# Cross-attention stage: double-buffered output tile with its store to x2 issued one round later

A Trainium2 kernel in raw Bass, reviewed for correctness before it was run.

## The reference

~~~python
import numpy as np
import jax
import jax.numpy as jnp
def _softmax(x, axis=-1):
    return jax.nn.softmax(x, axis=axis)
def _gelu(x):
    return jax.nn.gelu(x, approximate=True)
def _silu(x):
    return jax.nn.silu(x)
def _sigmoid(x):
    return jax.nn.sigmoid(x)
def _layernorm(x, axis=-1, eps=1e-05):
    m = jnp.mean(x, axis=axis, keepdims=True)
    v = jnp.var(x, axis=axis, keepdims=True)
    return (x - m) / jnp.sqrt(v + eps)
def _scatter_add(tgt, idx, src, axis=0):
    return tgt.at[idx].add(src)
def _segment_sum(src, seg, n):
    return jax.ops.segment_sum(src, seg, n)
kernel_name = 'mk_decoder_postln_d1_seqx_r8_846ae0'
def setup_inputs(seed: int=0):
    np.random.seed(seed)
    _w = jnp.asarray
    def _rec_inputs():
        import jax
        import jax.numpy as jnp
        _rk = jax.random.key(seed)
        x = 7.22e-05 + 1 * jax.random.normal(jax.random.fold_in(_rk, 1), (64, 64, 256), jnp.float32)
        _lenS = 64 - jax.random.randint(jax.random.fold_in(_rk, 7), (64,), 0, max(1, 64 // 4) + 1, jnp.int32)
        _lenS2 = 64 - jax.random.randint(jax.random.fold_in(_rk, 8), (64,), 0, max(1, 64 // 4) + 1, jnp.int32)
        _ctx_1024P = jax.random.normal(jax.random.fold_in(_rk, 11), (64, 16, 128), jnp.float32)
        _ctx_1024c = jax.random.dirichlet(jax.random.fold_in(_rk, 511), 0.3 * jnp.ones((16,), jnp.float32), (64, 64))
        _ctx_1024t = jnp.einsum('bsk,bkd->bsd', _ctx_1024c, _ctx_1024P)
        _ctx_1024t = _ctx_1024t * jax.lax.rsqrt(jnp.mean(jnp.square(_ctx_1024t)) + 1e-12) * 0.953939
        ctx_1024 = -1.39393e-06 + 0.999914 * (_ctx_1024t + 0.3 * jax.random.normal(jax.random.fold_in(_rk, 611), (64, 64, 128), jnp.float32))
        fside_BxSx2_0 = jax.random.uniform(jax.random.fold_in(_rk, 12), (64, 64, 2), jnp.float32, 0.0, 0.999707)
        return (x, ctx_1024, fside_BxSx2_0)
    x, ctx_1024, fside_BxSx2_0 = _rec_inputs()
    def _L0_attn_setup():
        import jax, jax.numpy as jnp
        import numpy as np
        DIM = 256
        D_STATE = 128
        D_CONV = 4
        N_HEADS = 48
        N_GROUPS = 1
        D_HEAD = 64
        D_INNER = N_HEADS * D_HEAD
        EPS = 1e-05
        RES_MULT = 1.0
        SEQ = 128
        BATCH = 1
        def _rms(x, w, eps=EPS):
            return x * jax.lax.rsqrt(jnp.mean(x * x, axis=-1, keepdims=True) + eps) * w
        def _forward(x, norm_w, in_proj_w, conv_w, conv_b, dt_bias, A_log, D_param, inner_norm_w, out_proj_w, conv_state, ssm_state):
            b, s, _ = x.shape
            xn = _rms(x, norm_w)
            proj = xn @ in_proj_w.T
            gn = N_GROUPS * D_STATE
            z, xc, B, C, dt = jnp.split(proj, [D_INNER, 2 * D_INNER, 2 * D_INNER + gn, 2 * D_INNER + 2 * gn], axis=-1)
            xc = jnp.moveaxis(xc, 1, 2)
            xp = jnp.concatenate([jnp.broadcast_to(conv_state, (b, D_INNER, D_CONV - 1)), xc], axis=-1)
            conv_out = conv_b[None, :, None] + sum((conv_w[None, :, k, None] * xp[:, :, k:k + s] for k in range(D_CONV)))
            xc = jax.nn.silu(conv_out)
            x_ssm = jnp.moveaxis(xc, 1, 2).reshape(b, s, N_HEADS, D_HEAD)
            hpg = N_HEADS // N_GROUPS
            B = jnp.repeat(B.reshape(b, s, N_GROUPS, D_STATE), hpg, axis=2)
            C = jnp.repeat(C.reshape(b, s, N_GROUPS, D_STATE), hpg, axis=2)
            dt = jax.nn.softplus(dt + dt_bias)
            A = -jnp.exp(A_log)
            h0 = jnp.broadcast_to(ssm_state, (b, N_HEADS, D_STATE, D_HEAD))
            def step(h, ins):
                x_t, B_t, C_t, dt_t = ins
                dA = jnp.exp(A * dt_t)[..., None, None]
                h = dA * h + B_t[..., :, None] * x_t[..., None, :]
                y_t = jnp.einsum('bhnp,bhn->bhp', h, C_t) + D_param[None, :, None] * x_t
                return (h, y_t)
            _, ys = jax.lax.scan(step, h0, (jnp.moveaxis(x_ssm, 1, 0), jnp.moveaxis(B, 1, 0), jnp.moveaxis(C, 1, 0), jnp.moveaxis(dt, 1, 0)))
            y = jnp.moveaxis(ys, 0, 1).reshape(b, s, D_INNER)
            y = _rms(y, inner_norm_w)
            y = y * jax.nn.silu(z)
            out = y @ out_proj_w.T
            return x + out * RES_MULT
        key = jax.random.key(seed)
        ks = jax.random.split(key, 12)
        d_in_proj = 2 * D_INNER + 2 * N_GROUPS * D_STATE + N_HEADS
        return {'x': jax.random.normal(ks[0], (BATCH, SEQ, DIM), jnp.float32), 'norm_w': jnp.ones((DIM,), jnp.float32), 'in_proj_w': 0.02 * jax.random.normal(ks[1], (d_in_proj, DIM), jnp.float32), 'conv_w': 0.02 * jax.random.normal(ks[2], (D_INNER, D_CONV), jnp.float32), 'conv_b': 0.01 * jax.random.normal(ks[3], (D_INNER,), jnp.float32), 'dt_bias': 0.1 * jax.random.normal(ks[4], (N_HEADS,), jnp.float32), 'A_log': 0.1 * jax.random.normal(ks[5], (N_HEADS,), jnp.float32), 'D_param': 0.1 * jax.random.normal(ks[6], (N_HEADS,), jnp.float32), 'inner_norm_w': jnp.ones((D_INNER,), jnp.float32), 'out_proj_w': 0.02 * jax.random.normal(ks[7], (DIM, D_INNER), jnp.float32), 'conv_state': jnp.zeros((1, D_INNER, D_CONV - 1), jnp.float32), 'ssm_state': jnp.zeros((1, N_HEADS, D_STATE, D_HEAD), jnp.float32)}
    _L0_attn_all = _L0_attn_setup()
    _L0_attn_in = {k: v for k, v in _L0_attn_all.items() if k in ('norm_w', 'in_proj_w', 'conv_w', 'conv_b', 'dt_bias', 'A_log', 'D_param', 'inner_norm_w', 'out_proj_w', 'conv_state', 'ssm_state')}
    del _L0_attn_all
    def _L0_xattn_setup():
        import jax, jax.numpy as jnp
        import numpy as np
        DIM = 256
        CTX_DIM = 128
        N_HEADS = 32
        HEAD_DIM = DIM // N_HEADS
        POS_DIM = 2
        B, N, CTXN = (2, 256, 256)
        ROPE_BASE = 10000.0
        def apply_axial_rope(x, pos):
            b, n, h, d = x.shape
            p = pos.shape[-1]
            dpa = d // p
            half = dpa // 2
            freqs = ROPE_BASE ** (-jnp.arange(half, dtype=x.dtype) / half)
            ang = pos[..., :, None] * freqs
            cos = jnp.cos(ang)[:, :, None, :, :]
            sin = jnp.sin(ang)[:, :, None, :, :]
            xr = x.reshape(b, n, h, p, half, 2)
            x1, x2 = (xr[..., 0], xr[..., 1])
            out = jnp.stack([x1 * cos - x2 * sin, x1 * sin + x2 * cos], axis=-1)
            return out.reshape(b, n, h, d)
        key = jax.random.key(seed)
        ks = jax.random.split(key, 8)
        x = jax.random.normal(ks[0], (B, N, DIM), jnp.float32)
        ctx = jax.random.normal(ks[1], (B, CTXN, CTX_DIM), jnp.float32)
        pos_map = jax.random.uniform(ks[2], (B, N, POS_DIM), jnp.float32)
        ctx_pos_map = jax.random.uniform(ks[3], (B, CTXN, POS_DIM), jnp.float32)
        Wq = jax.random.normal(ks[4], (DIM, DIM), jnp.float32) / np.sqrt(DIM)
        Wkv = jax.random.normal(ks[5], (CTX_DIM, 2 * DIM), jnp.float32) / np.sqrt(CTX_DIM)
        Wout = jax.random.normal(ks[6], (DIM, DIM), jnp.float32) / np.sqrt(DIM)
        bout = jnp.zeros((DIM,), jnp.float32)
        return {'x': x, 'ctx': ctx, 'pos_map': pos_map, 'ctx_pos_map': ctx_pos_map, 'Wq': Wq, 'Wkv': Wkv, 'Wout': Wout, 'bout': bout}
    _L0_xattn_all = _L0_xattn_setup()
    _L0_xattn_in = {k: v for k, v in _L0_xattn_all.items() if k in ('Wq', 'Wkv', 'Wout', 'bout')}
    del _L0_xattn_all
    def _L0_ffn_setup():
        import jax, jax.numpy as jnp
        import numpy as np
        DIM = 256
        HID = 704
        ZERO_POINT = 128.0
        def _qlinear(x, wq, scale):
            W = (wq.astype(jnp.float32) - ZERO_POINT) * scale[:, None]
            return jnp.einsum('bsd,hd->bsh', x, W)
        key = jax.random.key(seed)
        ks = jax.random.split(key, 7)
        B, S = (4, 256)
        sg = jax.random.uniform(ks[1], (HID,)) * (0.02 / np.sqrt(DIM)) + 0.0001
        su = jax.random.uniform(ks[3], (HID,)) * (0.02 / np.sqrt(DIM)) + 0.0001
        sd = jax.random.uniform(ks[5], (DIM,)) * (0.02 / np.sqrt(HID)) + 0.0001
        return {'x': jax.random.normal(ks[0], (B, S, DIM), dtype=jnp.float32), 'wq_gate': jax.random.randint(ks[2], (HID, DIM), 0, 32, dtype=jnp.int32), 's_gate': sg, 'wq_up': jax.random.randint(ks[4], (HID, DIM), 0, 32, dtype=jnp.int32), 's_up': su, 'wq_down': jax.random.randint(ks[6], (DIM, HID), 0, 32, dtype=jnp.int32), 's_down': sd}
    _L0_ffn_all = _L0_ffn_setup()
    _L0_ffn_in = {k: v for k, v in _L0_ffn_all.items() if k in ('wq_gate', 's_gate', 'wq_up', 's_up', 'wq_down', 's_down')}
    del _L0_ffn_all
    return {'x': x, 'ctx_1024': ctx_1024, 'fside_BxSx2_0': fside_BxSx2_0, 'L0_attn_norm_w': _L0_attn_in['norm_w'], 'L0_attn_in_proj_w': _L0_attn_in['in_proj_w'], 'L0_attn_conv_w': _L0_attn_in['conv_w'], 'L0_attn_conv_b': _L0_attn_in['conv_b'], 'L0_attn_dt_bias': _L0_attn_in['dt_bias'], 'L0_attn_A_log': _L0_attn_in['A_log'], 'L0_attn_D_param': _L0_attn_in['D_param'], 'L0_attn_inner_norm_w': _L0_attn_in['inner_norm_w'], 'L0_attn_out_proj_w': _L0_attn_in['out_proj_w'], 'L0_attn_conv_state': _L0_attn_in['conv_state'], 'L0_attn_ssm_state': _L0_attn_in['ssm_state'], 'L0_xattn_Wq': _L0_xattn_in['Wq'], 'L0_xattn_Wkv': _L0_xattn_in['Wkv'], 'L0_xattn_Wout': _L0_xattn_in['Wout'], 'L0_xattn_bout': _L0_xattn_in['bout'], 'L0_ffn_wq_gate': _L0_ffn_in['wq_gate'], 'L0_ffn_s_gate': _L0_ffn_in['s_gate'], 'L0_ffn_wq_up': _L0_ffn_in['wq_up'], 'L0_ffn_s_up': _L0_ffn_in['s_up'], 'L0_ffn_wq_down': _L0_ffn_in['wq_down'], 'L0_ffn_s_down': _L0_ffn_in['s_down']}
def reference(x, ctx_1024, fside_BxSx2_0, L0_attn_norm_w, L0_attn_in_proj_w, L0_attn_conv_w, L0_attn_conv_b, L0_attn_dt_bias, L0_attn_A_log, L0_attn_D_param, L0_attn_inner_norm_w, L0_attn_out_proj_w, L0_attn_conv_state, L0_attn_ssm_state, L0_xattn_Wq, L0_xattn_Wkv, L0_xattn_Wout, L0_xattn_bout, L0_ffn_wq_gate, L0_ffn_s_gate, L0_ffn_wq_up, L0_ffn_s_up, L0_ffn_wq_down, L0_ffn_s_down):
    import jax
    import jax.numpy as jnp
    def _L0_attn_ref(x, norm_w, in_proj_w, conv_w, conv_b, dt_bias, A_log, D_param, inner_norm_w, out_proj_w, conv_state, ssm_state):
        import jax, jax.numpy as jnp
        import numpy as np
        DIM = 256
        D_STATE = 128
        D_CONV = 4
        N_HEADS = 48
        N_GROUPS = 1
        D_HEAD = 64
        D_INNER = N_HEADS * D_HEAD
        EPS = 1e-05
        RES_MULT = 1.0
        SEQ = 128
        BATCH = 1
        def _rms(x, w, eps=EPS):
            return x * jax.lax.rsqrt(jnp.mean(x * x, axis=-1, keepdims=True) + eps) * w
        def _forward(x, norm_w, in_proj_w, conv_w, conv_b, dt_bias, A_log, D_param, inner_norm_w, out_proj_w, conv_state, ssm_state):
            b, s, _ = x.shape
            xn = _rms(x, norm_w)
            proj = xn @ in_proj_w.T
            gn = N_GROUPS * D_STATE
            z, xc, B, C, dt = jnp.split(proj, [D_INNER, 2 * D_INNER, 2 * D_INNER + gn, 2 * D_INNER + 2 * gn], axis=-1)
            xc = jnp.moveaxis(xc, 1, 2)
            xp = jnp.concatenate([jnp.broadcast_to(conv_state, (b, D_INNER, D_CONV - 1)), xc], axis=-1)
            conv_out = conv_b[None, :, None] + sum((conv_w[None, :, k, None] * xp[:, :, k:k + s] for k in range(D_CONV)))
            xc = jax.nn.silu(conv_out)
            x_ssm = jnp.moveaxis(xc, 1, 2).reshape(b, s, N_HEADS, D_HEAD)
            hpg = N_HEADS // N_GROUPS
            B = jnp.repeat(B.reshape(b, s, N_GROUPS, D_STATE), hpg, axis=2)
            C = jnp.repeat(C.reshape(b, s, N_GROUPS, D_STATE), hpg, axis=2)
            dt = jax.nn.softplus(dt + dt_bias)
            A = -jnp.exp(A_log)
            h0 = jnp.broadcast_to(ssm_state, (b, N_HEADS, D_STATE, D_HEAD))
            def step(h, ins):
                x_t, B_t, C_t, dt_t = ins
                dA = jnp.exp(A * dt_t)[..., None, None]
                h = dA * h + B_t[..., :, None] * x_t[..., None, :]
                y_t = jnp.einsum('bhnp,bhn->bhp', h, C_t) + D_param[None, :, None] * x_t
                return (h, y_t)
            _, ys = jax.lax.scan(step, h0, (jnp.moveaxis(x_ssm, 1, 0), jnp.moveaxis(B, 1, 0), jnp.moveaxis(C, 1, 0), jnp.moveaxis(dt, 1, 0)))
            y = jnp.moveaxis(ys, 0, 1).reshape(b, s, D_INNER)
            y = _rms(y, inner_norm_w)
            y = y * jax.nn.silu(z)
            out = y @ out_proj_w.T
            return x + out * RES_MULT
        return _forward(x, norm_w, in_proj_w, conv_w, conv_b, dt_bias, A_log, D_param, inner_norm_w, out_proj_w, conv_state, ssm_state)
    def _L0_xattn_ref(x, ctx, pos_map, ctx_pos_map, Wq, Wkv, Wout, bout):
        import jax, jax.numpy as jnp
        import numpy as np
        DIM = 256
        CTX_DIM = 128
        N_HEADS = 32
        HEAD_DIM = DIM // N_HEADS
        POS_DIM = 2
        B, N, CTXN = (2, 256, 256)
        ROPE_BASE = 10000.0
        def apply_axial_rope(x, pos):
            b, n, h, d = x.shape
            p = pos.shape[-1]
            dpa = d // p
            half = dpa // 2
            freqs = ROPE_BASE ** (-jnp.arange(half, dtype=x.dtype) / half)
            ang = pos[..., :, None] * freqs
            cos = jnp.cos(ang)[:, :, None, :, :]
            sin = jnp.sin(ang)[:, :, None, :, :]
            xr = x.reshape(b, n, h, p, half, 2)
            x1, x2 = (xr[..., 0], xr[..., 1])
            out = jnp.stack([x1 * cos - x2 * sin, x1 * sin + x2 * cos], axis=-1)
            return out.reshape(b, n, h, d)
        b, n, _ = x.shape
        ctx_n = ctx.shape[1]
        q = (x @ Wq).reshape(b, n, N_HEADS, HEAD_DIM)
        k, v = jnp.split(ctx @ Wkv, 2, axis=-1)
        k = k.reshape(b, ctx_n, N_HEADS, HEAD_DIM)
        v = v.reshape(b, ctx_n, N_HEADS, HEAD_DIM)
        q = apply_axial_rope(q, pos_map)
        k = apply_axial_rope(k, ctx_pos_map)
        scale = 1.0 / np.sqrt(HEAD_DIM).astype(np.float32)
        logits = jnp.einsum('bqhd,bkhd->bhqk', q, k) * scale
        w = jax.nn.softmax(logits, axis=-1)
        attn = jnp.einsum('bhqk,bkhd->bqhd', w, v)
        attn = attn.reshape(b, n, N_HEADS * HEAD_DIM)
        return attn @ Wout + bout
    def _L0_ffn_ref(x, wq_gate, s_gate, wq_up, s_up, wq_down, s_down):
        import jax, jax.numpy as jnp
        import numpy as np
        DIM = 256
        HID = 704
        ZERO_POINT = 128.0
        def _qlinear(x, wq, scale):
            W = (wq.astype(jnp.float32) - ZERO_POINT) * scale[:, None]
            return jnp.einsum('bsd,hd->bsh', x, W)
        gate = _qlinear(x, wq_gate, s_gate)
        gate = jax.nn.silu(gate)
        up = _qlinear(x, wq_up, s_up)
        return _qlinear(gate * up, wq_down, s_down)
    x = _layernorm(x + _L0_attn_ref(x, L0_attn_norm_w, L0_attn_in_proj_w, L0_attn_conv_w, L0_attn_conv_b, L0_attn_dt_bias, L0_attn_A_log, L0_attn_D_param, L0_attn_inner_norm_w, L0_attn_out_proj_w, L0_attn_conv_state, L0_attn_ssm_state), axis=-1)
    x = _layernorm(x + _L0_xattn_ref(x, ctx_1024, fside_BxSx2_0, fside_BxSx2_0, L0_xattn_Wq, L0_xattn_Wkv, L0_xattn_Wout, L0_xattn_bout), axis=-1)
    x = _layernorm(x + _L0_ffn_ref(x, L0_ffn_wq_gate, L0_ffn_s_gate, L0_ffn_wq_up, L0_ffn_s_up, L0_ffn_wq_down, L0_ffn_s_down), axis=-1)
    return x
_drawn_inputs = setup_inputs
def setup_inputs(seed=0):
    import zlib
    import numpy as np
    out = dict(_drawn_inputs(seed))
    spreads = {'L0_attn_norm_w': (1.0, 0.2),
     'L0_attn_inner_norm_w': (1.0, 0.6),
     'L0_attn_conv_state': (0.0, 0.8),
     'L0_attn_ssm_state': (0.0, 0.1),
     'L0_xattn_bout': (0.0, 0.1)}
    factors = {'L0_attn_dt_bias': 8.0,
     'L0_attn_A_log': 6.158,
     'L0_attn_D_param': 5.247,
     'L0_ffn_s_gate': 8.0,
     'L0_ffn_s_up': 8.0,
     'L0_ffn_s_down': 8.0}
    for name, (base, spread) in spreads.items():
        noise = np.random.default_rng([zlib.crc32(name.encode()), seed]).standard_normal(out[name].shape)
        drawn = base * np.exp(spread * noise) if base else spread * noise
        out[name] = jnp.asarray(drawn.astype(out[name].dtype))
    for name, factor in factors.items():
        out[name] = (out[name] * factor).astype(out[name].dtype)
    return out
~~~

## The kernel before

This version passed the check below.

Parts that the change does not touch are left out, as marked.

~~~python
import concourse.bass as bass
from concourse import mybir
from contextlib import ExitStack
F32 = mybir.dt.float32
F32R = mybir.dt.float32r
I32 = mybir.dt.int32
ALU = mybir.AluOpType
ACT = mybir.ActivationFunctionType
AX = mybir.AxisListType
P = 128
SEQS, S, D = 64, 64, 256
TOKENS = SEQS * S
KT = D // P
GT = 512
GROUPS = TOKENS // GT
TILES = GT // P
HEADS, HP, N = 48, 64, 128
INNER = HEADS * HP
PAIRS = HEADS // 2
TAPS = 4
BATCH = 3
RMS_EPS = 1e-5
LN_EPS = 1e-5
R_MOV, R_STA = 4, 16
R_ALL = R_MOV + R_STA + S
C_W, C_CB, C_IW, C_CS, C_EDGE, C_N = 0, 4, 5, 6, 9, 12
ROW_DMAS = 16
LN_STEPS = 8 + 2 * TILES
CONST_STEPS = 2 + 9 + 1 + 4 + 1
AUX = 2 * N + HEADS
def pools(nc, ctx):
    def sb(name, shape, dt=F32):
        return ctx.enter_context(nc.sbuf_tensor(name, shape, dt))
    def ps(name, shape=(P, 512)):
        return ctx.enter_context(nc.psum_tensor(name, list(shape), F32))
    def sem(name):
        return ctx.enter_context(nc.semaphore(name))
# ... lines 38 to 43 left out
def setup_weights(nc, pair_w, pair_split):
    cols = pair_w.shape[2]
    with ExitStack() as ctx:
# ... lines 47 to 76 left out
        def _(dve):
            for k in range(PAIRS):
                q = k % 2
                dve.wait_ge(hi_done, k + 1)
                dve.tensor_tensor(hl[:, q, 1, :], raw[:, q, :], hl[:, q, 0, :].bitcast(F32),
                                  ALU.subtract).then_inc(lo_done, 1)
def mixer(nc, x, pair_split, aux_w, dt_par, chan_par, d_rows, norm_w, wout, x1,
          mov_rows, sta_rows, ec_rows,
# ... lines 85 to 87 left out
    with ExitStack() as ctx:
# ... lines 89 to 140 left out
        ry = sb("ry", [P, TILES])
        r1 = xs
        st6 = sb("st6", [P, TILES, 6])
        mv = sb("mv", [P, TILES, 3])
        rl = sb("rl", [P, TILES])
        xo = sb("xo", [P, TILES, D])
        b_xc, b_z, b_ch, b_ec, b_xt, b_y = (ps(f"bank_{n}") for n in ("xc", "z", "ch", "ec", "xt", "y"))
        b_out = [ps("bank_out0"), ps("bank_out1")]
# ... lines 149 to 157 left out
        def _(sp):
# ... lines 159 to 164 left out
            with sp.Fori(0, GROUPS) as g:
                sp.wait_ge(s["ln_a"], LN_STEPS * g)
                sp.dma_start(xa[:], xg[bass.ds(g, 1)].squeeze(0)).then_inc(s["x_in"], 16)
                sp.wait_ge(s["cum_hl"], 2 * (g + 1))
                for hl in range(2):
# ... lines 170 to 190 left out
                def stage(k, q, free):
                    if free:
                        sp.wait_ge(s["pe_ec"], g * PAIRS + k - 1)
                    sp.dma_start(wst[:, q].bitcast(F32), pair_split[bass.ds(k, 1)].squeeze(0)).then_inc(s[f"wst{q}"], 16)
                    sp.dma_start(ecr[:, q].bitcast(F32), ec_rows[bass.ds(k, 1)].rearrange("k l h t -> (k l h) t")
                                 ).then_inc(s[f"wst{q}"], 16)
                sp.wait_ge(s["pe_ec"], g * PAIRS)
# ... lines 198 to 202 left out
                sp.wait_ge(s["ln_done"], TILES * (g + 1))
                sp.dma_start(x1g[bass.ds(g, 1)].squeeze(0), xo[:]).then_inc(s["out_st"], 16)
            sp.wait_ge(s["out_st"], 16 * GROUPS)
        @block.gpsimd
        def _(pool):
# ... lines 208 to 211 left out
            with pool.Fori(0, GROUPS) as g:
                def gdk(k, q, first):
# ... lines 214 to 218 left out
                    pool.tensor_tensor(gd[:, q], spread(g_sb[:], 2, 2), spread(
                        dd[:, bass.ds(k, 1)].squeeze(1), 1, TILES), ALU.add).then_inc(s["pool_gd"], 1)
                def mk(k, q, first):
                    pool.wait_ge(s["pool_gd"], g * PAIRS + k + 1)
                    pool.wait_ge(s["exp_done"], (g + 1) * PAIRS)
                    if not first:
                        pool.wait_ge(s["pe_intra"], g * PAIRS + k - 1)
                    pool.tensor_tensor(mb[S:P, q, :, :, S:P], e_sb[S:P, bass.ds(k, 1)].squeeze(1),
                                       gd[S:P, q], ALU.mult).then_inc(s["pool_m"], 1)
                last_pair = PAIRS - 1
# ... lines 229 to 253 left out
                pool.wait_ge(s["var_done"], g + 1)
                pool.tensor_tensor(rl[:], rl[:], mhalf[:], ALU.pow).then_inc(s["pool_pow"], 1)
        @block.scalar
        def _(act):
# ... lines 258 to 260 left out
            with act.Fori(0, GROUPS) as g:
# ... lines 262 to 282 left out
                def conv0(k, q, first):
                    act.wait_ge(s["pe_xc"], g * PAIRS + k + 1)
                    if not first:
                        act.wait_ge(s["pe_xt"], g * PAIRS + k - 1)
                    pk = par[:, bass.ds(k, 1)].squeeze(1)
                    act.activation(acc[:, q], b_xc[:], ACT.Identity, scale=pk[:, 3:4],
                                   bias=pk[:, C_CB:C_CB + 1]).then_inc(s["act_conv"], 1)
# ... lines 290 to 321 left out
        def _(dve):
            dve.wait_ge(s["con_act"], 2)
            n_con = [0]
            def const(ins):
                ins.then_inc(s["con"], 1)
                n_con[0] += 1
                dve.wait_ge(s["con"], n_con[0])
            const(dve.tensor_tensor(aux_lo[:], aux_raw, aux_hi[:].bitcast(F32), ALU.subtract))
            const(dve.tensor_scalar(a_neg[:], a_neg[:], -1.0, None, ALU.mult))
            for t in range(TAPS - 1):
# ... lines 332 to 342 left out
            with dve.Fori(0, GROUPS) as g:
# ... lines 344 to 349 left out
                for kt, bank in ((0, b_xc), (1, b_z)):
                    dve.scalar_tensor_tensor(xl[:, kt], bank[:], norm_c[:, kt:kt + 1], xh[:, kt].bitcast(F32),
                                             ALU.mult, ALU.subtract).then_inc(s["xl_done"], 1)
                dve.wait_ge(s["aux_done"], 3 * (g + 1))
                dve.tensor_scalar(dv[:, 0], b_ch[0:HEADS, :], dtp[:, 0:1], None, ALU.add).then_inc(s["v_done"], 1)
                dve.wait_ge(s["bc_act"], 2 * (g + 1))
                dve.tensor_copy(ch[:], c_sb[:]).then_inc(s["cc_done"], 1)
                dve.wait_ge(s["cc_done"], 2 * g + 1)
                dve.tensor_tensor(cl[:], c_sb[:], ch[:].bitcast(F32), ALU.subtract).then_inc(s["cc_done"], 1)
                dve.wait_ge(s["sp_act"], 3 * (g + 1))
                dve.scalar_tensor_tensor(dv[:, 1], dv[:, 0], 0.0, dv[:, 1], ALU.max, ALU.add).then_inc(s["dt_dve"], 1)
# ... lines 361 to 367 left out
                dve.wait_ge(s["cum_hl"], 2 * g + 1)
                dve.tensor_tensor(rowsr[:, 1], cum[:], rowsr[:, 0].bitcast(F32), ALU.subtract).then_inc(s["cum_hl"], 1)
                dve.wait_ge(s["ec_act"], g + 1)
                dve.tensor_copy(rowsr[:, 2], ecs).then_inc(s["ec_hl"], 1)
                dve.wait_ge(s["ec_hl"], 2 * g + 1)
                dve.tensor_tensor(rowsr[:, 3], ecs, rowsr[:, 2].bitcast(F32), ALU.subtract).then_inc(s["ec_hl"], 1)
                dve.wait_ge(s["g_pe"], g + 1)
                for half in range(2):
# ... lines 376 to 380 left out
                def tap(k, q, j):
# ... lines 382 to 386 left out
                    else:
                        dve.wait_ge(s["dve_tap"], TAPS * n + j - 1)
                    w = par[:, bass.ds(k, 1)].squeeze(1)[:, TAPS - 1 - j:TAPS - j]
                    dve.scalar_tensor_tensor(a3[:, :, j:S], x3[:, :, 0:S - j], w, a3[:, :, j:S],
                                             ALU.mult, ALU.add).then_inc(s["dve_tap"], 1)
                def front(k, q):
                    a3 = acc[:, q].rearrange("p (b s) -> p b s", s=S)[:, :, 0:TAPS - 1]
                    dve.wait_ge(s["dve_tap"], TAPS * (g * PAIRS + k) + TAPS - 1)
                    dve.tensor_tensor(a3, a3, spread(par[:, bass.ds(k, 1)].squeeze(1)[:, C_EDGE:C_N], 1, 2 * TILES),
                                      ALU.add).then_inc(s["dve_tap"], 1)
                def init_term(k, q):
# ... lines 398 to 401 left out
                def decay_mat(k, q, first):
                    n = g * PAIRS + k
                    dve.wait_ge(s["pool_gd"], n + 1)
                    if not first:
                        dve.wait_ge(s["pe_intra"], n - 1)
                    dve.tensor_tensor(mb[0:S, q, :, :, 0:S], e_sb[0:S, bass.ds(k, 1)].squeeze(1), gd[0:S, q],
                                      ALU.mult).then_inc(s["dve_m"], 1)
                def add_init(k, q, first):
# ... lines 410 to 415 left out
                def gate(k, q, first):
# ... lines 417 to 419 left out
                    if not first:
                        dve.wait_ge(s["pe_out"], n - 1)
                    dve.scalar_tensor_tensor(yz[:, q], y[:, q], par[:, bass.ds(k, 1)].squeeze(1)[:, C_IW:C_IW + 1],
                                             sz[:, q], ALU.mult, ALU.mult).then_inc(s["dve_gate"], 1)
                tap(0, 0, 1)
# ... lines 425 to 459 left out
                upto()
                step(dve.tensor_scalar(r1[:], xa[:], 2.0, None, ALU.mult))
                upto()
                dve.wait_ge(s["pool_pow"], 3 * g + 2)
                for t in range(TILES):
                    step(dve.scalar_tensor_tensor(r1[:, t], b_out[t // 2][:, (t % 2) * D:(t % 2) * D + D],
                                                  ry[:, t:t + 1], r1[:, t], ALU.mult, ALU.add))
                upto()
                for t in range(TILES):
                    step(dve.bn_stats(st6[:, t], r1[:, t]))
                upto()
                step(dve.tensor_tensor(mv[:, :, 0], st6[:, :, 1], st6[:, :, 4], ALU.add))
                step(dve.tensor_tensor(mv[:, :, 1], st6[:, :, 1], st6[:, :, 4], ALU.subtract))
                step(dve.tensor_tensor(mv[:, :, 2], st6[:, :, 2], st6[:, :, 5], ALU.add))
                upto()
                step(dve.tensor_scalar(mv[:, :, 0], mv[:, :, 0], 0.5, None, ALU.mult))
                step(dve.tensor_tensor(mv[:, :, 1], mv[:, :, 1], mv[:, :, 1], ALU.mult))
                step(dve.tensor_scalar(mv[:, :, 2], mv[:, :, 2], 1.0 / D, LN_EPS, ALU.mult, ALU.add))
                upto()
                dve.scalar_tensor_tensor(rl[:], mv[:, :, 1], 0.25, mv[:, :, 2], ALU.mult, ALU.add
                                         ).then_inc(s["var_done"], 1)
                dve.wait_ge(s["pool_pow"], 3 * g + 3)
                dve.wait_ge(s["out_st"], 16 * g)
                for t in range(TILES):
                    dve.tensor_scalar(xo[:, t], r1[:, t], mv[:, t, 0:1], rl[:, t:t + 1], ALU.subtract,
                                      ALU.mult).then_inc(s["ln_done"], 1)
                assert la == LN_STEPS
        @block.tensor
        def _(pe):
# ... lines 489 to 498 left out
            with pe.Fori(0, GROUPS) as g:
# ... lines 500 to 563 left out
                def out_proj(k, q, start=False, stop=False):
                    pe.wait_ge(s["dve_gate"], g * PAIRS + k + 1)
                    for t in range(TILES):
                        last = pe.matmul(b_out[t // 2][:, (t % 2) * D:(t % 2) * D + D], yz[:, q, t * P:(t + 1) * P],
                                         wo[:, bass.ds(k, 1)].squeeze(1), start=start and t % 2 == 0, stop=stop,
                                         skip_group_check=True)
                    last.then_inc(s["pe_out"], 1)
# ... lines 571 to 577 left out
                    to_tokens(k, q)
                step(0, 0, 0, age=0)
                step(1, 0, 1, age=1)
                step(2, 1, 0, age=2)
                step(3, 1, 1, age=3)
                with pe.Fori(2, PAIRS // 2) as j:
                    step(2 * j, j, 0, age=4)
                    step(2 * j + 1, j, 1, age=5)
                intra(PAIRS - 1, 1)
                out_proj(PAIRS - 2, 0)
                out_proj(PAIRS - 1, 1, stop=True)
                pe.wait_ge(s["pool_sq"], (g + 1) * PAIRS)
                pe.wait_ge(s["dve_yadd"], (g + 1) * PAIRS)
                for t in range(TILES):
                    last = pe.matmul(b_y[:, t:t + 1], ssq[:, t * P:(t + 1) * P], ones[:], start=True, stop=True)
                last.then_inc(s["sum_pe"], 1)
X_HEADS, XD, CTX = 32, 8, 128
CT = D // P
NT = TOKENS // P
PEEL = 4
LN_T = 6
PI2 = 6.283185307179586
PI2_HI = 6.28125
PI2_LO = PI2 - PI2_HI
ROUND = 12582912.0
def cross(nc, x1, ctx_in, pos, wq, wkv, wout, bout, x2, k_ident, k_freq, k_heads, k_ones4):
    x1t = x1.rearrange("(t p) d -> t p d", p=P)
    ctt = ctx_in.rearrange("(t p) d -> t p d", p=P)
    x2t = x2.rearrange("(t p) d -> t p d", p=P)
    with ExitStack() as ctx:
        sb, ps, sem = pools(nc, ctx)
        ident = sb("c_ident", [P, P])
        freq = sb("c_freq", [P, 2])
        heads4 = sb("c_heads4", [P, 4, S])
        ones4 = sb("c_ones4", [P, P])
        mhalf = sb("c_mhalf", [P, 1])
        wq_s = sb("c_wq", [P, KT, D])
        wkv_s = sb("c_wkv", [P, 2 * D])
        wo_s = sb("c_wo", [P, CT, D])
        bo_s = sb("c_bo", [P, D])
        pos_s = sb("c_pos", [P, NT, 2])
        ang = sb("c_ang", [P, NT, 4])
        tmp = sb("c_tmp", [P, NT, 4])
        red = sb("c_red", [P, NT, 4])
        trig = sb("c_trig", [P, 3, NT, 4])
        xin = sb("c_xin", [P, 2, D])
        cin = sb("c_cin", [P, 2, CTX])
        xT = sb("c_xT", [P, 2, 3 * P])
        cdup = sb("c_cdup", [P, 2, 2, 2, S])
        rt = sb("c_rt", [P, 2, 2 * X_HEADS, 4, 2])
        ru = sb("c_ru", [P, 2, 2 * X_HEADS, 4, 2])
        rqk = sb("c_rqk", [P, 2, 2 * D])
        qT = sb("c_qT", [P, 2, CT, P])
        kbd = sb("c_kbd", [P, 2, 2 * CT, 4, S])
        v4 = sb("c_v4", [P, 2, 2, 8, 2, S])
        xb = sb("c_xb", [P, 2, D])
        mx = sb("c_mx", [P, 4, 8])
        pr = sb("c_pr", [P, 4, 8, S])
        pT = sb("c_pT", [P, 4, 4, P])
        rec = sb("c_rec", [P, CT * P])
        aT = sb("c_aT", [P, CT * P])
        r1 = sb("c_r1", [P, D])
        st6 = sb("c_st6", [P, 6])
        mv = sb("c_mv", [P, 3])
        rl = sb("c_rl", [P, 1])
        xo = sb("c_xo", [P, D])
        b_s = [ps(f"c_bank_s{i}") for i in range(4)]
        b_tx, b_qk, b_v, b_t = (ps(f"c_bank_{n}") for n in ("tx", "qk", "v", "t"))
        names = ("par fill trig_dve trig_act in0 in1 t_x act_x act_cd p_qk p_v ropet ropeu ropeu2 rope2 p_t act_q kbd v4 xb "
                 "p_s mx sub ex p_pt pt_act pt_dve p_pv rec at p_out ln lnb var pw xo out").split()
        s = {n: sem("c_" + n) for n in names}
        block = ctx.enter_context(nc.Block())
        def rounds(eng, body):
            for i in range(PEEL):
                body(i, i, i % 2, True, i >= 1, i >= 2)
            with eng.Fori(PEEL // 2, NT // 2) as j:
                for q in range(2):
                    body(PEEL, 2 * j + q, q, True, True, True)
            body(PEEL, NT, 0, False, True, True)
            body(PEEL, NT + 1, 1, False, False, True)
        @block.sync
        def _(sp):
            for dst, src in ((ident[:], k_ident), (freq[:], k_freq), (heads4[:], k_heads), (ones4[:], k_ones4),
                             (wq_s[:], wq.rearrange("(k p) n -> p k n", p=P)), (wkv_s[:], wkv),
                             (wo_s[:], wout.rearrange("(k p) n -> p k n", p=P)),
                             (bo_s[:], bout.partition_broadcast(P)),
                             (pos_s[:], pos.rearrange("(t p) a -> p t a", p=P))):
                sp.dma_start(dst, src).then_inc(s["par"], 16)
            def body(r, i, q, a, b, c):
                if a:
                    if r >= 2:
                        sp.wait_ge(s["t_x"], i - 1)
                        sp.wait_ge(s["xb"], i - 1)
                    sp.dma_start(xin[:, q], x1t[bass.ds(i, 1)].squeeze(0)).then_inc(s[f"in{q}"], 16)
                    sp.dma_start(cin[:, q], ctt[bass.ds(i, 1)].squeeze(0)).then_inc(s[f"in{q}"], 16)
                if c:
                    sp.wait_ge(s["xo"], i - 1)
                    sp.dma_start(x2t[bass.ds(i - 2, 1)].squeeze(0), xo[:]).then_inc(s["out"], 16)
            rounds(sp, body)
            sp.wait_ge(s["out"], 16 * NT)
        @block.gpsimd
        def _(pool):
            pool.memset(v4[:], 0.0).then_inc(s["fill"], 1)
            pool.memset(mhalf[:], -0.5).then_inc(s["fill"], 1)
            pool.wait_ge(s["fill"], 2)
            pool.wait_ge(s["par"], 16 * 9)
            def body(r, i, q, a, b, c):
                if a:
                    pool.wait_ge(s["ropet"], i + 1)
                    pool.wait_ge(s["ropeu"], 2 * (i + 1))
                    if r >= 2:
                        pool.wait_ge(s["p_t"], i - 1)
                    pool.tensor_tensor(rqk[:, q], rt[:, q].rearrange("p h a b -> p (h a b)"),
                                       ru[:, q].rearrange("p h a b -> p (h a b)"), ALU.add).then_inc(s["rope2"], 1)
                if c:
                    pool.wait_ge(s["var"], i - 1)
                    pool.tensor_tensor(rl[:], rl[:], mhalf[:], ALU.pow).then_inc(s["pw"], 1)
                if a:
                    pool.wait_ge(s[f"in{q}"], 16 * (i - q) + 32)
                    if r >= 2:
                        pool.wait_ge(s["ln"], LN_T * (i - 2) + 1)
                    pool.tensor_tensor(xb[:, q], xin[:, q], bo_s[:], ALU.add).then_inc(s["xb"], 1)
            rounds(pool, body)
        @block.scalar
        def _(act):
            act.wait_ge(s["trig_dve"], TRIG_STEPS)
            act.activation(trig[:, 1], ang[:], ACT.Sin).then_inc(s["trig_act"], 1)
            act.activation(trig[:, 0], red[:], ACT.Sin).then_inc(s["trig_act"], 1)
            def body(r, i, q, a, b, c):
                if a:
                    act.wait_ge(s["t_x"], i + 1)
                    if r >= 2:
                        act.wait_ge(s["p_v"], i - 1)
                    act.activation(xT[:, q], b_tx[:, 0:3 * P], ACT.Copy).then_inc(s["act_x"], 1)
                    act.activation(cdup[:, q], spread(b_tx[:, 2 * P:3 * P].rearrange("p (b k) -> p b k", b=2), 2, 2),
                                   ACT.Copy).then_inc(s["act_cd"], 1)
                if b:
                    n = i - 1
                    for r4 in range(4):
                        act.wait_ge(s["sub"], 4 * n + r4 + 1)
                        act.activation(pr[:, r4], pr[:, r4], ACT.Exp, scale=XD ** -0.5).then_inc(s["ex"], 1)
                    for r4 in range(2):
                        act.wait_ge(s["p_pt"], 4 * n + r4 + 1)
                        if r4 == 0 and r >= 2:
                            act.wait_ge(s["p_pv"], n)
                        act.activation(pT[:, r4], b_s[r4][:].rearrange("p (n t) -> p n t", t=P),
                                       ACT.Copy).then_inc(s["pt_act"], 1)
                if a:
                    act.wait_ge(s["kbd"], i + 1)
                    if r >= 2:
                        act.wait_ge(s["p_s"], 4 * (i - 1))
                    act.activation(qT[:, q], b_t[:, 0:CT * P].rearrange("p (c t) -> p c t", c=CT),
                                   ACT.Copy).then_inc(s["act_q"], 1)
            rounds(act, body)
        @block.vector
        def _(dve):
            n_trig = [0]
            def trig_step(ins):
                ins.then_inc(s["trig_dve"], 1)
                n_trig[0] += 1
                dve.wait_ge(s["trig_dve"], n_trig[0])
            dve.wait_ge(s["par"], 16 * 9)
            trig_step(dve.tensor_tensor(ang[:].rearrange("p t (a f) -> p (t a) f", f=2),
                                        spread(pos_s[:].rearrange("p t a -> p (t a)"), 2, 2),
                                        spread(freq[:], 1, NT * 2), ALU.mult))
            trig_step(dve.tensor_scalar(red[:], ang[:], PI2 / 4, None, ALU.add))
            for a in (ang, red):
                trig_step(dve.tensor_scalar(tmp[:], a[:], 1.0 / PI2, ROUND, ALU.mult, ALU.add))
                trig_step(dve.tensor_scalar(tmp[:], tmp[:], -ROUND, None, ALU.add))
                for part in (PI2_HI, PI2_LO):
                    trig_step(dve.scalar_tensor_tensor(a[:], tmp[:], -part, a[:], ALU.mult, ALU.add))
            dve.wait_ge(s["trig_act"], 2)
            dve.tensor_scalar(trig[:, 2], trig[:, 1], -1.0, None, ALU.mult).then_inc(s["trig_dve"], 1)
            dve.wait_ge(s["trig_dve"], n_trig[0] + 1)
            assert n_trig[0] == TRIG_STEPS
            def rope(r, i, q):
                qk = b_qk[:].rearrange("p (h a b) -> p h a b", a=4, b=2)
                tr = [trig[:, n, bass.ds(i, 1)].squeeze(1) for n in range(3)]
                dve.wait_ge(s["p_qk"], i + 1)
                if r >= 2:
                    dve.wait_ge(s["rope2"], i - 1)
                dve.tensor_tensor(rt[:, q], qk, spread(spread(tr[0], 2, 2), 1, 2 * X_HEADS),
                                  ALU.mult).then_inc(s["ropet"], 1)
                for half, t3 in ((0, tr[2]), (1, tr[1])):
                    dve.tensor_tensor(ru[:, q, :, :, half], qk[:, :, :, 1 - half], spread(t3, 1, 2 * X_HEADS),
                                      ALU.mult).then_inc(s["ropeu"], 1)
            def values(r, i, q):
                dve.wait_ge(s["p_v"], i + 1)
                if r >= 2:
                    dve.wait_ge(s["p_pv"], i - 1)
                for b in range(2):
                    for hp in range(2):
                        h = slice(hp * S, hp * S + S)
                        dve.tensor_copy(v4[h, q, b, :, :, hp * XD:(hp + 1) * XD], b_v[h, b * D:(b + 1) * D].rearrange(
                            "p (g r h d) -> p g r h d", g=8, r=2, h=2)[:, :, :, hp]).then_inc(s["v4"], 1)
            def keys(r, i, q):
                dve.wait_ge(s["p_t"], i + 1)
                if r >= 2:
                    dve.wait_ge(s["p_s"], 4 * (i - 1))
                dve.tensor_tensor(kbd[:, q], spread(b_t[:, CT * P:2 * CT * P].rearrange("p (c k) -> p c k", k=S), 2, 4),
                                  spread(heads4[:], 1, 2 * CT), ALU.mult).then_inc(s["kbd"], 1)
            def maxima(r, n):
                def subtract(r4):
                    dve.wait_ge(s["mx"], 4 * n + r4 + 1)
                    if r4 == 0 and r >= 2:
                        dve.wait_ge(s["p_pt"], 4 * n)
                    dve.tensor_tensor(pr[:, r4], b_s[r4][:].rearrange("p (h k) -> p h k", k=S),
                                      spread(mx[:, r4], 2, S), ALU.subtract).then_inc(s["sub"], 1)
                for r4 in range(4):
                    dve.wait_ge(s["p_s"], 4 * n + r4 + 1)
                    dve.tensor_reduce(mx[:, r4], b_s[r4][:].rearrange("p (h k) -> p h k", k=S), AX.X, ALU.max
                                      ).then_inc(s["mx"], 1)
                    if r4 >= 1:
                        subtract(r4 - 1)
                subtract(3)
            def probs_out(r, n):
                for r4 in range(2, 4):
                    dve.wait_ge(s["p_pt"], 4 * n + r4 + 1)
                    if r4 == 2 and r >= 2:
                        dve.wait_ge(s["p_pv"], n)
                    dve.tensor_copy(pT[:, r4], b_s[r4][:].rearrange("p (n t) -> p n t", t=P)).then_inc(s["pt_dve"], 1)
            def normalise(n):
                dve.wait_ge(s["p_pv"], n + 1)
                dve.reciprocal(rec[:], b_v[:, CT * P:2 * CT * P]).then_inc(s["rec"], 1)
                dve.wait_ge(s["rec"], n + 1)
                dve.tensor_tensor(aT[:], b_v[:, 0:CT * P], rec[:], ALU.mult).then_inc(s["at"], 1)
            def finish(r, m, q):
                dve.wait_ge(s["p_out"], m + 1)
                dve.tensor_tensor(r1[:], b_tx[:, 0:D], xb[:, q], ALU.add).then_inc(s["ln"], 1)
                layernorm_tile(dve, s, m, r1, st6, mv, rl)
                dve.wait_ge(s["pw"], m + 1)
                if r >= 3:
                    dve.wait_ge(s["out"], 16 * m)
                dve.tensor_scalar(xo[:], r1[:], mv[:, 0:1], rl[:], ALU.subtract, ALU.mult).then_inc(s["xo"], 1)
            def body(r, i, q, a, b, c):
                if b:
                    maxima(r, i - 1)
                if a:
                    rope(r, i, q)
                    values(r, i, q)
                if b:
                    probs_out(r, i - 1)
                if a:
                    keys(r, i, q)
                if c:
                    finish(r, i - 2, q)
                if b:
                    normalise(i - 1)
            rounds(dve, body)
        @block.tensor
        def _(pe):
            pe.wait_ge(s["par"], 16 * 9)
            pe.wait_ge(s["fill"], 2)
            def transpose_in(r, i, q):
                pe.wait_ge(s[f"in{q}"], 16 * (i - q) + 32)
                if r >= 3:
                    pe.wait_ge(s["ln"], LN_T * (i - 3) + 1)
                for c in range(CT):
                    pe.transpose(b_tx[:, c * P:(c + 1) * P], xin[:, q, c * P:(c + 1) * P], ident[:])
                pe.transpose(b_tx[:, 2 * P:3 * P], cin[:, q], ident[:]).then_inc(s["t_x"], 1)
            def scores(r, n, q):
                pe.wait_ge(s["act_q"], n + 1)
                pe.wait_ge(s["kbd"], n + 1)
                if r >= 2:
                    pe.wait_ge(s["pt_act"], 2 * n)
                    pe.wait_ge(s["pt_dve"], 2 * n)
                for r4 in range(4):
                    rows = slice(32 * r4, 32 * r4 + 32)
                    for c in range(CT):
                        for b in range(2):
                            last = pe.matmul(b_s[r4][b * S:(b + 1) * S, c * 4 * S:(c + 1) * 4 * S],
                                             qT[rows, q, c, b * S:(b + 1) * S],
                                             kbd[rows, q, 2 * c + b].rearrange("p a k -> p (a k)"),
                                             start=True, stop=True)
                    last.then_inc(s["p_s"], 1)
            def project(r, i, q):
                pe.wait_ge(s["act_x"], i + 1)
                if r >= 1:
                    pe.wait_ge(s["ropeu"], 2 * i)
                    pe.wait_ge(s["ropet"], i)
                for c in range(KT):
                    pe.matmul(b_qk[:, 0:D], xT[:, q, c * P:(c + 1) * P], wq_s[:, c], start=c == 0, stop=c == KT - 1)
                pe.matmul(b_qk[:, D:2 * D], xT[:, q, 2 * P:3 * P], wkv_s[:, 0:D], start=True, stop=True
                          ).then_inc(s["p_qk"], 1)
                pe.wait_ge(s["act_cd"], i + 1)
                if r >= 1:
                    pe.wait_ge(s["v4"], 4 * i)
                if r >= 2:
                    pe.wait_ge(s["at"], i - 1)
                for b in range(2):
                    last = pe.matmul(b_v[:, b * D:(b + 1) * D], cdup[:, q, b].rearrange("p a k -> p (a k)"),
                                     wkv_s[:, D:2 * D], start=True, stop=True)
                last.then_inc(s["p_v"], 1)
            def out_proj(m, a):
                pe.wait_ge(s["at"], m + 1)
                if a:
                    pe.wait_ge(s["act_cd"], m + 3)
                else:
                    pe.wait_ge(s["ln"], LN_T * (m - 1) + 1)
# ... lines 877 to 924 left out
TRIG_STEPS = 10
def layernorm_tile(dve, s, i, r1, st6, mv, rl):
    n = LN_T * i
    dve.wait_ge(s["ln"], n + 1)
    dve.bn_stats(st6[:], r1[:]).then_inc(s["ln"], 1)
    dve.wait_ge(s["ln"], n + 2)
    dve.tensor_tensor(mv[:, 0:2], st6[:, 1:3], st6[:, 4:6], ALU.add).then_inc(s["ln"], 1)
    dve.tensor_tensor(mv[:, 2:3], st6[:, 1:2], st6[:, 4:5], ALU.subtract).then_inc(s["ln"], 1)
    dve.wait_ge(s["ln"], n + 4)
    dve.tensor_scalar(mv[:, 0:1], mv[:, 0:1], 0.5, None, ALU.mult).then_inc(s["ln"], 1)
    dve.tensor_tensor(mv[:, 2:3], mv[:, 2:3], mv[:, 2:3], ALU.mult).then_inc(s["ln"], 1)
    dve.wait_ge(s["ln"], n + 6)
    dve.tensor_scalar(rl[:], mv[:, 1:2], 1.0 / D, LN_EPS, ALU.mult, ALU.add).then_inc(s["lnb"], 1)
    dve.wait_ge(s["lnb"], i + 1)
    dve.scalar_tensor_tensor(rl[:], mv[:, 2:3], 0.25, rl[:], ALU.mult, ALU.add).then_inc(s["var"], 1)
HID = 704
HC = (HID + P - 1) // P
def ffn(nc, x2, wg, wu, wd, sc, sdown, out, k_ident):
    x2g = x2.rearrange("(g t p) d -> g p t d", p=P, t=TILES)
    og = out.rearrange("(g t p) d -> g p t d", p=P, t=TILES)
    with ExitStack() as ctx:
# ... lines 946 to 957 left out
        hid = sb("f_hid", [P, 2, GT])
        r1 = sb("f_r1", [P, TILES, D])
        st6 = sb("f_st6", [P, TILES, 6])
        mv = sb("f_mv", [P, TILES, 3])
        rl = sb("f_rl", [P, TILES])
        xo = sb("f_xo", [P, TILES, D])
        b_t = [ps(f"f_bank_t{i}") for i in range(2)]
        b_g = [ps(f"f_bank_g{i}") for i in range(2)]
        b_u = [ps(f"f_bank_u{i}") for i in range(2)]
        b_o = [ps(f"f_bank_o{i}") for i in range(2)]
        names = "par fill con in0 in1 t_x act_x p_g p_u sg hid p_o ln var pw xo out".split()
        s = {n: sem("f_" + n) for n in names}
        block = ctx.enter_context(nc.Block())
        LN_G = 8 + TILES
        sizes = [min(P, HID - c * P) for c in range(HC)]
        @block.sync
        def _(sp):
# ... lines 975 to 977 left out
            with sp.Fori(0, GROUPS // 2) as j:
                for q in range(2):
                    g = 2 * j + q
                    if q == 0:
                        sp.wait_ge(s["ln"], LN_G * 2 * j)
                    sp.dma_start(xin[:, q], x2g[bass.ds(g, 1)].squeeze(0)).then_inc(s[f"in{q}"], 16)
                for q in range(2):
                    g = 2 * j + q
                    sp.wait_ge(s["xo"], TILES * (g + 1))
                    sp.dma_start(og[bass.ds(g, 1)].squeeze(0), xo[:]).then_inc(s["out"], 16)
            sp.wait_ge(s["out"], 16 * GROUPS)
        @block.gpsimd
        def _(pool):
# ... lines 991 to 993 left out
            with pool.Fori(0, GROUPS) as g:
                pool.wait_ge(s["var"], g + 1)
                pool.tensor_tensor(rl[:], rl[:], mhalf[:], ALU.pow).then_inc(s["pw"], 1)
        @block.scalar
        def _(act):
# ... lines 999 to 1014 left out
        def _(dve):
# ... lines 1016 to 1020 left out
            with dve.Fori(0, GROUPS // 2) as j:
                for q in range(2):
# ... lines 1023 to 1040 left out
                    for half in range(2):
                        h = slice(2 * half, 2 * half + 2)
                        step(dve.tensor_tensor(r1[:, h], b_o[half][:].rearrange("p (t d) -> p t d", d=D),
                                               xin[:, q, h], ALU.add))
                    upto()
                    for t in range(TILES):
                        step(dve.bn_stats(st6[:, t], r1[:, t]))
                    upto()
                    step(dve.tensor_tensor(mv[:, :, 0], st6[:, :, 1], st6[:, :, 4], ALU.add))
                    step(dve.tensor_tensor(mv[:, :, 1], st6[:, :, 1], st6[:, :, 4], ALU.subtract))
                    step(dve.tensor_tensor(mv[:, :, 2], st6[:, :, 2], st6[:, :, 5], ALU.add))
                    upto()
                    step(dve.tensor_scalar(mv[:, :, 0], mv[:, :, 0], 0.5, None, ALU.mult))
                    step(dve.tensor_tensor(mv[:, :, 1], mv[:, :, 1], mv[:, :, 1], ALU.mult))
                    step(dve.tensor_scalar(mv[:, :, 2], mv[:, :, 2], 1.0 / D, LN_EPS, ALU.mult, ALU.add))
                    upto()
                    dve.scalar_tensor_tensor(rl[:], mv[:, :, 1], 0.25, mv[:, :, 2], ALU.mult, ALU.add
                                             ).then_inc(s["var"], 1)
                    dve.wait_ge(s["pw"], g + 1)
                    dve.wait_ge(s["out"], 16 * g)
                    for t in range(TILES):
                        last = dve.tensor_scalar(xo[:, t], r1[:, t], mv[:, t, 0:1], rl[:, t:t + 1], ALU.subtract,
                                                 ALU.mult).then_inc(s["xo"], 1)
                    assert la == LN_G
        @block.tensor
# ... lines 1066 to 1099 left out
_SCRATCH = {"pair_split": (PAIRS, P, 2, 5 * P), "mov_rows": (PAIRS, 2, 2, TILES, 2, S),
            "sta_rows": (PAIRS, 2, TILES, 2, P), "ec_rows": (PAIRS, 2, 2, GT),
            "x1": (TOKENS, D), "x2": (TOKENS, D)}
def constants(np):
# ... lines 1104 to 1112 left out
    consts = {
        "k_ident": np.eye(P), "k_eye2": np.tile(np.eye(S), (2, 1)),
        "k_reset": np.tile((np.arange(GT) % S != 0) * 1.0, (HEADS, 1)),
        "k_mov": mov, "k_sta": sta,
        "k_sel": (np.arange(4)[:, None] % 2 == p // HP) * 1.0,
        "k_freq": np.tile([[1.0, 10000.0 ** -0.5]], (P, 1)),
# ... lines 1119 to 1161 left out
def kernel(**inputs):
# ... lines 1163 to 1167 left out
    d = {k: nc.dram_tensor(k, v.shape, mybir.dt.from_np(v.dtype), kind="ExternalInput").ap() for k, v in arrays.items()}
    d.update({k: nc.dram_tensor(k, shape, F32).ap() for k, shape in _SCRATCH.items()})
    out = nc.dram_tensor("out", (TOKENS, D), F32, kind="ExternalOutput").ap()
# ... lines 1171 to 1174 left out
~~~

## The change

The cross-attention stage kept its normalised output in one SBUF tile, so each tile's last Vector step waited for the previous store, and the Sync queue waited for the current tile before it could go on to the next loads. The change gives `xo` two halves chosen by tile parity and moves the store of tile `i - 3` into round `i`, behind that round's loads. The Vector engine then waits only for the store from two tiles back, so store latency leaves the critical path and prefetches are issued sooner.

~~~diff
--- before.py
+++ after.py
@@ -639,9 +639,9 @@
         r1 = sb("c_r1", [P, D])
         st6 = sb("c_st6", [P, 6])
         mv = sb("c_mv", [P, 3])
         rl = sb("c_rl", [P, 1])
-        xo = sb("c_xo", [P, D])
+        xo = sb("c_xo", [P, 2, D])
         b_s = [ps(f"c_bank_s{i}") for i in range(4)]
         b_tx, b_qk, b_v, b_t = (ps(f"c_bank_{n}") for n in ("tx", "qk", "v", "t"))
         names = ("par fill trig_dve trig_act in0 in1 t_x act_x act_cd p_qk p_v ropet ropeu ropeu2 rope2 p_t act_q kbd v4 xb "
                  "p_s mx sub ex p_pt pt_act pt_dve p_pv rec at p_out ln lnb var pw xo out").split()
@@ -662,19 +662,22 @@
                              (wo_s[:], wout.rearrange("(k p) n -> p k n", p=P)),
                              (bo_s[:], bout.partition_broadcast(P)),
                              (pos_s[:], pos.rearrange("(t p) a -> p t a", p=P))):
                 sp.dma_start(dst, src).then_inc(s["par"], 16)
+            def store(m, q):
+                sp.wait_ge(s["xo"], m + 1)
+                sp.dma_start(x2t[bass.ds(m, 1)].squeeze(0), xo[:, q]).then_inc(s["out"], 16)
             def body(r, i, q, a, b, c):
                 if a:
                     if r >= 2:
                         sp.wait_ge(s["t_x"], i - 1)
                         sp.wait_ge(s["xb"], i - 1)
                     sp.dma_start(xin[:, q], x1t[bass.ds(i, 1)].squeeze(0)).then_inc(s[f"in{q}"], 16)
                     sp.dma_start(cin[:, q], ctt[bass.ds(i, 1)].squeeze(0)).then_inc(s[f"in{q}"], 16)
-                if c:
-                    sp.wait_ge(s["xo"], i - 1)
-                    sp.dma_start(x2t[bass.ds(i - 2, 1)].squeeze(0), xo[:]).then_inc(s["out"], 16)
+                if r >= 3:
+                    store(i - 3, 1 - q)
             rounds(sp, body)
+            store(NT - 1, 1)
             sp.wait_ge(s["out"], 16 * NT)
         @block.gpsimd
         def _(pool):
             pool.memset(v4[:], 0.0).then_inc(s["fill"], 1)
@@ -805,11 +808,11 @@
                 dve.wait_ge(s["p_out"], m + 1)
                 dve.tensor_tensor(r1[:], b_tx[:, 0:D], xb[:, q], ALU.add).then_inc(s["ln"], 1)
                 layernorm_tile(dve, s, m, r1, st6, mv, rl)
                 dve.wait_ge(s["pw"], m + 1)
-                if r >= 3:
-                    dve.wait_ge(s["out"], 16 * m)
-                dve.tensor_scalar(xo[:], r1[:], mv[:, 0:1], rl[:], ALU.subtract, ALU.mult).then_inc(s["xo"], 1)
+                if r >= 4:
+                    dve.wait_ge(s["out"], 16 * (m - 1))
+                dve.tensor_scalar(xo[:, q], r1[:], mv[:, 0:1], rl[:], ALU.subtract, ALU.mult).then_inc(s["xo"], 1)
             def body(r, i, q, a, b, c):
                 if b:
                     maxima(r, i - 1)
                 if a:
~~~

## The check

The check is the build for the chip, then a run in the instruction-level simulator with its race detector on. The run must end, and the outputs must be finite and agree with the reference within bounds. The ways it can end:

A. it passes
B. a data race: two accesses to the same memory (SBUF, PSUM or DRAM) that nothing orders, a PSUM bank conflict among them
C. a semaphore race: a wait that different increments can meet, or an increment or clear that is not ordered with a wait and can change what the wait sees
D. deadlock or hang: instructions wait on each other for ever, whether the build finds the cycle, the simulator stops, or the run times out
E. NaN or inf turns up in an output or on the way
F. wrong values: finite, but they differ from the reference by more than the check allows
G. a read of memory that was never written or still holds another tile's data, or an access out of bounds
H. the build refuses the kernel: no space, an operand or instruction that the hardware rules do not allow, or a check of the builder such as low-precision accumulation
I. the chip stops the program with an error

## The review, before the run

**Store coverage and indices.** `rounds` calls the body for i = 0..3 with r = i, for i = 4..31 in the loop with r = 4, and then for i = 32 and 33. `if r >= 3: store(i - 3, 1 - q)` therefore stores tiles 0 to 30, and `store(NT - 1, 1)` adds tile 31. Each tile is stored once. `finish` writes `xo[:, q]` for m = i - 2, so its half is m % 2. The store of m = i - 3 in round i uses 1 - q, which is also m % 2. Tile 31 is in half 1. Safe.

**RAW on xo.** `sp.wait_ge(s["xo"], m + 1)` follows one increment per tile from one in-order engine. Safe.

**WAR on xo.** Tile m overwrites the half that store m - 2 reads. The guard is `dve.wait_ge(s["out"], 16 * (m - 1))`, with r >= 4 meaning m >= 2. As a count of finished stores it is right: stores 0..m-2 are m - 1 stores. The first use of each half, m = 0 and 1, needs no wait.

The doubt is which increments can make up that count. Every store adds 16 to the single semaphore `out`. Store m - 1 needs only `xo >= m`, so it can be issued before DVE reaches its wait for tile m. Nothing makes it wait for store m - 2 to land. `finish(m - 1)` waited only for `16 * (m - 2)`, which covers stores up to m - 3. The Sync waits in between are on `t_x`, `xb` and `xo`, and none of them follows from store m - 2 completing.

Take m = 2. DVE waits for out >= 16, meaning store 0. Tile 1 finishes at r = 3 with no wait on `out`, so stores 0 and 1 can both be in flight. Fifteen increments from store 0 and one from store 1 also make 16. If no other wait shows store 0 complete, DVE could then overwrite half 0 while store 0 still reads it.

The Trainium skill's page "DMA: Bandwidth & Descriptors" says that a DMA's increments come from up to 16 engines finishing independently, that one issuing queue does not give FIFO completion, and that each in-flight slot needs its own semaphore. A round is probably much longer than a store, so the values may come out right in a run. Timing is not an ordering, though.

The old code had no such problem. It waited for `16 * m` before writing tile m, while store m could not yet be issued. At most one store was outstanding and the threshold was the full total. The loads in this stage follow the same discipline: `in0` and `in1` are separate, and a parity's next pair is issued only after `t_x` and `xb` show that the last pair was consumed.

**Loads.** `xin` and `cin` reuse is still guarded by `t_x >= i - 1` and `xb >= i - 1`, covering the PE transposes and the Pool add two tiles back. Moving the store wait removes no ordering these buffers need.

**Deadlock.** In round i Sync waits for tile i - 3, which DVE finishes in its round i - 1. DVE for tile m needs store m - 2, issued in Sync round m + 1 after loads that depend only on earlier tiles. In the tail, tile 31 needs stores 0..29, and store 29 is issued at i = 32. No cycle.

**End of stage.** `sp.wait_ge(s["out"], 16 * NT)` waits for 512, the total of all 32 stores, so x2 is complete before the next stage reads it. A wait for the full total is unambiguous.

**Space, shapes, numerics.** `xo` grows by 1 KiB per partition; the stage's tiles come to roughly 80 KiB, well within SBUF. `xo[:, q]` is [P, D] on both sides of the copy. The arithmetic and the PSUM banks are unchanged.

**Least trusted place.** The `out` semaphore, shared by two stores in flight, with a partial wait on it in `finish`. A detector that does not treat same-queue DMA completions as ordered should object to this wait. It could instead report the overwrite of `xo` as a data race, or accept the kernel if it models the queue as FIFO.

Chances: A 16%, B 8%, C 71%, D 1%, E 0.5%, F 1.5%, G 0.5%, H 1%, I 0.5%.

Forecast: C

## The result

The version failed with a semaphore race.

~~~text
SemaphoreRace: DVE (I-2503) waits for semaphore $199 c_out >= 464, which can be met by SP (I-1816) (incremented it to 464) and also by SP (I-1820) (incremented it to 480): on hardware the wait may pass after either.
~~~

## The repair

A later version passed the same check. Against the failing version:

~~~diff
--- before.py
+++ after.py
@@ -638,19 +638,19 @@
         aT = sb("c_aT", [P, CT * P])
         r1 = sb("c_r1", [P, D])
         st6 = sb("c_st6", [P, 6])
         mv = sb("c_mv", [P, 3])
         rl = sb("c_rl", [P, 1])
         xo = sb("c_xo", [P, 2, D])
         b_s = [ps(f"c_bank_s{i}") for i in range(4)]
         b_tx, b_qk, b_v, b_t = (ps(f"c_bank_{n}") for n in ("tx", "qk", "v", "t"))
         names = ("par fill trig_dve trig_act in0 in1 t_x act_x act_cd p_qk p_v ropet ropeu ropeu2 rope2 p_t act_q kbd v4 xb "
-                 "p_s mx sub ex p_pt pt_act pt_dve p_pv rec at p_out ln lnb var pw xo out").split()
+                 "p_s mx sub ex p_pt pt_act pt_dve p_pv rec at p_out ln lnb var pw xo out0 out1").split()
         s = {n: sem("c_" + n) for n in names}
         block = ctx.enter_context(nc.Block())
         def rounds(eng, body):
             for i in range(PEEL):
                 body(i, i, i % 2, True, i >= 1, i >= 2)
             with eng.Fori(PEEL // 2, NT // 2) as j:
                 for q in range(2):
                     body(PEEL, 2 * j + q, q, True, True, True)
             body(PEEL, NT, 0, False, True, True)
@@ -659,31 +659,32 @@
         def _(sp):
             for dst, src in ((ident[:], k_ident), (freq[:], k_freq), (heads4[:], k_heads), (ones4[:], k_ones4),
                              (wq_s[:], wq.rearrange("(k p) n -> p k n", p=P)), (wkv_s[:], wkv),
                              (wo_s[:], wout.rearrange("(k p) n -> p k n", p=P)),
                              (bo_s[:], bout.partition_broadcast(P)),
                              (pos_s[:], pos.rearrange("(t p) a -> p t a", p=P))):
                 sp.dma_start(dst, src).then_inc(s["par"], 16)
             def store(m, q):
                 sp.wait_ge(s["xo"], m + 1)
-                sp.dma_start(x2t[bass.ds(m, 1)].squeeze(0), xo[:, q]).then_inc(s["out"], 16)
+                sp.dma_start(x2t[bass.ds(m, 1)].squeeze(0), xo[:, q]).then_inc(s[f"out{q}"], 16)
             def body(r, i, q, a, b, c):
                 if a:
                     if r >= 2:
                         sp.wait_ge(s["t_x"], i - 1)
                         sp.wait_ge(s["xb"], i - 1)
                     sp.dma_start(xin[:, q], x1t[bass.ds(i, 1)].squeeze(0)).then_inc(s[f"in{q}"], 16)
                     sp.dma_start(cin[:, q], ctt[bass.ds(i, 1)].squeeze(0)).then_inc(s[f"in{q}"], 16)
                 if r >= 3:
                     store(i - 3, 1 - q)
             rounds(sp, body)
             store(NT - 1, 1)
-            sp.wait_ge(s["out"], 16 * NT)
+            for q in range(2):
+                sp.wait_ge(s[f"out{q}"], 16 * (NT // 2))
         @block.gpsimd
         def _(pool):
             pool.memset(v4[:], 0.0).then_inc(s["fill"], 1)
             pool.memset(mhalf[:], -0.5).then_inc(s["fill"], 1)
             pool.wait_ge(s["fill"], 2)
             pool.wait_ge(s["par"], 16 * 9)
             def body(r, i, q, a, b, c):
                 if a:
                     pool.wait_ge(s["ropet"], i + 1)
@@ -804,19 +805,19 @@
                 dve.reciprocal(rec[:], b_v[:, CT * P:2 * CT * P]).then_inc(s["rec"], 1)
                 dve.wait_ge(s["rec"], n + 1)
                 dve.tensor_tensor(aT[:], b_v[:, 0:CT * P], rec[:], ALU.mult).then_inc(s["at"], 1)
             def finish(r, m, q):
                 dve.wait_ge(s["p_out"], m + 1)
                 dve.tensor_tensor(r1[:], b_tx[:, 0:D], xb[:, q], ALU.add).then_inc(s["ln"], 1)
                 layernorm_tile(dve, s, m, r1, st6, mv, rl)
                 dve.wait_ge(s["pw"], m + 1)
                 if r >= 4:
-                    dve.wait_ge(s["out"], 16 * (m - 1))
+                    dve.wait_ge(s[f"out{q}"], 8 * (m - q))
                 dve.tensor_scalar(xo[:, q], r1[:], mv[:, 0:1], rl[:], ALU.subtract, ALU.mult).then_inc(s["xo"], 1)
             def body(r, i, q, a, b, c):
                 if b:
                     maxima(r, i - 1)
                 if a:
                     rope(r, i, q)
                     values(r, i, q)
                 if b:
                     probs_out(r, i - 1)
~~~

## Why

The fault lies in two lines taken together. Every store adds to one semaphore, in `sp.dma_start(x2t[bass.ds(m, 1)].squeeze(0), xo[:, q]).then_inc(s["out"], 16)`. The Vector engine then waits for less than everything that may be outstanding, in `dve.wait_ge(s["out"], 16 * (m - 1))`.

The message's numbers can be counted out. The threshold 464 is 16 × 29, so m - 1 = 29 and m = 30. That is the wait before tile 30 overwrites half 0 of `xo`, in round i = 32. It is meant to see stores 0 to 28, the last of which read the same half. The increment to 464 is the 29th, from store 28. The increment to 480 is the 30th, from store 29.

Store 28 is issued in Sync round 31 and store 29 in Sync round 32. The only wait between the two stores is `sp.wait_ge(s["xo"], m + 1)`, that is `xo >= 30`, because round 32 has no loads. Tile 29 satisfies it, and tile 29 is finished before DVE reaches its wait for tile 30. No line makes store 29 follow the completion of store 28, or follow DVE's wait. Both stores can therefore be in flight when DVE waits, and increments from either can carry the count to 464.

The version before had no such ambiguity. It waited for `16 * m` before tile m was written, while store m could not be issued until that write had finished. At most one store was outstanding, and the threshold was the full total. Doubling `xo` and lowering the threshold by one store allowed two stores in flight on a counter that cannot tell them apart.

The repair gives each half its own semaphore. The `names` line replaces `out` with `out0 out1`, the store increments `s[f"out{q}"]`, and the Vector wait becomes `dve.wait_ge(s[f"out{q}"], 8 * (m - q))`. For m = 30 and q = 0 that is 240, or 15 stores: the even tiles 0 to 28. The next increment of `out0` comes from store 30, which needs `xo >= 31` and so comes after the write that this wait guards. The threshold is again the full total of everything issued on that semaphore.

This is a cure and not a silencing: the wait now proves that the last store reading this half has landed. It keeps the two halves and the later issue of the stores.

The final wait changes only as a consequence. The old `sp.wait_ge(s["out"], 16 * NT)` was the total of all 32 stores and was not ambiguous. With two semaphores it becomes `16 * (NT // 2)` on each. No line of the repair is unrelated.

By the code, DVE waits on `out` in the same way from m = 2 onwards, and Sync can issue store 1 before store 0 has landed. The message names only m = 30, the first of these waits outside the loop. What is shown does not settle why the detector reported that one, or whether it would also have reported others.

## On a chip

It could do harm on a chip: the skill page "DMA: Bandwidth & Descriptors" says that up to 16 engines post a DMA's increments independently, and that two DMAs in flight on one semaphore let a wait pass early, which was observed on trn2. Here one engine that had finished both stores could make up for one that had not finished the earlier store, and DVE would then overwrite rows of `xo` still to be read, sending values of tile m into tile m - 2 of `x2`. By the code store m - 2 can be issued once tile m - 2 is finished, about two rounds before DVE reaches this wait, so this is probably rare; not run on a chip.

## The review in hindsight

The review was right, and the deciding step was to ask "which increments can make up that count" after finding the count itself correct. It then searched for any line that makes store m - 1 wait for store m - 2 to land and found none. It also compared the old threshold of `16 * m`, where only one store could be outstanding.

It worked the case at m = 2 with threshold 16, while the tool reported m = 30 with threshold 464. The pair of stores, m - 2 and m - 1, is the same. Its estimate of the tail was also sound: it placed store 29 at i = 32, where the tool's second increment belongs. The review left open that the detector might treat one queue's completions as ordered; the message shows that it does not order these two stores' increments.

## What to carry to other kernels

When a single buffer becomes two and a completion threshold is relaxed by one transfer, recount how many DMAs can be in flight on that semaphore. Ask of each wait on a DMA semaphore whether a later transfer on the same semaphore can be issued before the counted ones have landed; a correct count of finished transfers is not enough. Give each half its own semaphore, as the repair does, and check that the next increment on it cannot be issued until after the guarded write.
